# A change to a kernel

A Trainium2 kernel in Tile for eight cores. Each change is traced through the code before it is run; then its result is given, and at the end why.

## The kernel

This version passes the check below.

~~~python
import numpy as np
import ml_dtypes
import concourse.bass as bass
from concourse import mybir
BF = mybir.dt.bfloat16
F32 = mybir.dt.float32
F16 = mybir.dt.float16
U16 = mybir.dt.uint16
I16 = mybir.dt.int16
I32 = mybir.dt.int32
AF = mybir.ActivationFunctionType
ALU = mybir.AluOpType
AX = mybir.AxisListType
CAP = 64
NEG = -30000.0
BIG = 1e30
MEM = 2048.0
def input_shard_spec():
    return {"L0_attn_x": (("core_a", "core_b"), None, None)}
def _const_tables():
    p = np.arange(128)
    q = np.arange(128)
    ident = np.eye(128)
    upper = (p[:, None] < q[None, :]) * (-1.0 / MEM)
    ones = np.ones((128, 128))
    cur = np.where(p[:, None] < q[None, :], 0.0, NEG)
    prev = np.where(p[:, None] >= q[None, :], 0.0, NEG)
    mask_b = np.concatenate([cur, prev, cur, prev], 1)
    pool_mat = (p[:, None] // 16 == np.arange(8)[None, :]) / 16.0
    bd = (p[:, None] % 8 == np.arange(8)[None, :]).astype(np.float32)
    hmask = (p[:, None] // 16 == np.arange(8)[None, :]).astype(np.float32)
    a2 = (p[:, None] // 8 == q[None, :] % 16).astype(np.float32)
    first = np.concatenate([ident, upper, ones, ones * (-1.0 / MEM)], 1)
    common = np.concatenate([mask_b, pool_mat, bd, hmask, a2], 1)
    flags = []
    for hb in range(2):
        halo = prev if hb else np.full((128, 128), NEG)
        mask_a = np.concatenate([halo, cur, prev, cur], 1)
        lm = np.full((64, 512), NEG)
        if hb:
            lm[:32] = 0.0
        tok = np.arange(512)
        lm[32:] = np.where(np.arange(32)[:, None] < tok[None, :] // 16, 0.0, NEG)
        lm2 = np.concatenate([lm, lm], 0)
        flags.append(np.concatenate([mask_a, lm2], 1))
    f = ml_dtypes.bfloat16
    return first.astype(f), common.astype(f), np.stack(flags).astype(f)
def kernel(tc, ins, outs):
    nc = tc.nc
    x_d = ins["L0_attn_x"]
    out_d = outs[0]
    first_np, common_np, flags_np = _const_tables()
    first_d = nc.inline_tensor(first_np, name="const_first")
    common_d = nc.inline_tensor(common_np, name="const_common")
    flags_d = nc.inline_tensor(flags_np, name="const_flags")
    from contextlib import ExitStack
    with ExitStack() as es:
        wp = es.enter_context(tc.sbuf_pool(name="weights", bufs=1))
        sp = es.enter_context(tc.sbuf_pool(name="sb", bufs=1))
        ov = es.enter_context(tc.sbuf_pool(name="overlay", bufs=1))
        pp = es.enter_context(tc.psum_pool(name="ps", bufs=8))
        def bank(dt=F32, name="bank"):
            return pp.tile([128, 512 if dt == F32 else 1024], dt, name=name, tag="bank")
        def T(shape, dt, name, bufs=None):
            if bufs is None:
                return sp.tile(shape, dt, name=name)
            return sp.tile(shape, dt, name=name, bufs=bufs)
        x_own = T([128, 4, 256], BF, "x_own")
        x_prev = sp.tile([128, 4, 256], BF, name="x_prev", tag="xp")
        first = T([128, first_np.shape[1]], BF, "first")
        common = T([128, common_np.shape[1]], BF, "common")
        flags = T([128, flags_np.shape[2]], BF, "flags")
        gw = T([64, 256], BF, "gw")
        gbias = T([128, 64], BF, "gbias")
        wqkv = ov.tile([128, 2, 768], BF, name="wqkv", offset=30720 + 13312)
        rqw = T([128, 2, 64], BF, "rqw")
        rkvw = T([128, 2, 128], BF, "rkvw")
        outw = T([128, 2, 256], BF, "outw")
        wsg = T([128, 2, 128], BF, "wsg")
        wsu = T([128, 2, 128], BF, "wsu")
        wsd = T([128, 256], BF, "wsd")
        pid = nc.sync.partition_id()
        hb = pid % 2
        nc.sync.dma_start(out=x_own[:], in_=x_d[0, bass.ds(hb * 512, 512), :].rearrange("(t p) h -> p t h", p=128))
        nc.scalar.dma_start(out=gw[:], in_=ins["L0_ffn_gate_w"][:, :])
        nc.scalar.dma_start(out=first[:], in_=first_d[:, :])
        nc.scalar.dma_start(out=wqkv[:], in_=ins["L0_attn_qkv_w"].rearrange("(p c) f -> p c f", c=2))
        nc.sync.dma_start(out=gbias[:], in_=ins["L0_ffn_gate_bias"][:].partition_broadcast(128))
        nc.sync.dma_start(out=flags[:], in_=flags_d[bass.ds(hb, 1), :, :].rearrange("o p f -> p (o f)"))
        nc.sync.dma_start(out=common[:], in_=common_d[:, :])
        nc.sync.dma_start(out=x_prev[:], in_=x_d[0, 0:512, :].rearrange("(t p) h -> p t h", p=128))
        wg, wu, wd = [], [], []
        def load_chunk(i):
            if i < 6:
                wg.append(wp.tile([128, 8, 2, 128], BF, name=f"wg{i}"))
                wu.append(wp.tile([128, 8, 2, 128], BF, name=f"wu{i}"))
                wd.append(wp.tile([128, 8, 256], BF, name=f"wd{i}"))
            else:
                base = 16384 if i == 6 else 0
                wg.append(ov.tile([128, 8, 2, 128], BF, name=f"wg{i}", offset=base))
                wu.append(ov.tile([128, 8, 2, 128], BF, name=f"wu{i}", offset=base + 4096))
                wd.append(ov.tile([128, 8, 256], BF, name=f"wd{i}", offset=base + 8192))
            nc.sync.dma_start(out=wg[i][:], in_=ins["L0_ffn_We_gate"][8 * i:8 * i + 8].rearrange("e (p c) f -> p e c f", c=2))
            nc.sync.dma_start(out=wu[i][:], in_=ins["L0_ffn_We_up"][8 * i:8 * i + 8].rearrange("e (p c) f -> p e c f", c=2))
            nc.sync.dma_start(out=wd[i][:], in_=ins["L0_ffn_We_down"][8 * i:8 * i + 8].rearrange("e p h -> p e h"))
        nc.sync.dma_start(out=rqw[:], in_=ins["L0_attn_rq_w"].rearrange("(p c) f -> p c f", c=2))
        nc.sync.dma_start(out=rkvw[:], in_=ins["L0_attn_rkv_w"].rearrange("(p c) f -> p c f", c=2))
        load_chunk(0)
        nc.sync.dma_start(out=wsg[:], in_=ins["L0_ffn_Ws_gate"].rearrange("(p c) f -> p c f", c=2))
        nc.sync.dma_start(out=wsu[:], in_=ins["L0_ffn_Ws_up"].rearrange("(p c) f -> p c f", c=2))
        nc.sync.dma_start(out=wsd[:], in_=ins["L0_ffn_Ws_down"][:, :])
        nc.sync.dma_start(out=outw[:], in_=ins["L0_attn_out_w"].rearrange("(p c) f -> p c f", c=2))
        for i in range(1, 6):
            load_chunk(i)
        o = 0
        def cut(n):
            nonlocal o
            v = common[:, o:o + n]
            o += n
            return v
        ident, upper, ones, nones = [first[:, 128 * i:128 * i + 128] for i in range(4)]
        mask_b, pool_mat, bd, hmask, a2 = cut(512), cut(8), cut(8), cut(8), cut(128)
        mask_a, lmask = flags[:, 0:512], flags[:, 512:1024]
        warm = T([128, 2], F32, "warm")
        nc.vector.memset(warm[:], 0.0)
        nc.scalar.activation(warm[:, 1:2], warm[:, 0:1], AF.Tanh)
        iolo = T([128, 16, 8], F16, "iolo")
        nc.gpsimd.iota(iolo[:], pattern=[[1, 16], [0, 8]], base=0, channel_multiplier=0, allow_small_or_imprecise_dtypes=True)
        iohi = T([128, 4, 64], F16, "iohi")
        nc.gpsimd.iota(iohi[:], pattern=[[16, 4], [0, 64]], base=-2048, channel_multiplier=0, allow_small_or_imprecise_dtypes=True)
        tokid = T([128, 2], F32, "tokid")
        nc.gpsimd.iota(tokid[:], pattern=[[128, 2]], base=0, channel_multiplier=1, allow_small_or_imprecise_dtypes=True)
        io256 = T([128, 256], F16, "io256")
        nc.gpsimd.iota(io256[:], pattern=[[1, 256]], base=0, channel_multiplier=0, allow_small_or_imprecise_dtypes=True)
        wqk = ov.tile([128, 2, 2, 16, 32], BF, name="wqk", offset=30720 + 9216)
        nc.vector.memset(wqk[:], 0.0)
        brow = T([16, 4, 32], BF, "brow")
        nc.vector.memset(brow[:], 0.0)
        routp = T([128, 272], BF, "routp")
        nc.vector.memset(routp[:], 0.0)
        rqp = T([128, 2, 4, 32], BF, "rqp")
        rkp = T([128, 2, 4, 32], BF, "rkp")
        nc.vector.memset(rqp[:], 0.0)
        nc.vector.memset(rkp[:], 0.0)
        vaug = T([128, 5, 16, 18], BF, "vaug")
        nc.vector.memset(vaug[:, :, :, 17], 1.0)
        rvp = T([128, 4, 32], BF, "rvp")
        nc.vector.memset(rvp[:], 0.0)
        gs = T([128, 4, 12], F32, "gs")
        nc.vector.memset(gs[:, :, 8:12], BIG)
        g4 = T([128, 4, 12], F32, "g4")
        idxf = T([128, 2, 264], U16, "idxf")
        nc.vector.memset(idxf[:], 0)
        nc.gpsimd.dma_start(out=brow[0:8, :, 0:16], in_=ins["L0_attn_qkv_b"][0:512].rearrange("(r h d) -> r h d", h=4, d=16))
        nc.gpsimd.dma_start(out=brow[8:9, :, 0:16], in_=ins["L0_attn_rq_b"][:].rearrange("(r h d) -> r h d", h=4, d=16))
        nc.gpsimd.dma_start(out=brow[9:10, :, 0:16], in_=ins["L0_attn_rkv_b"][0:64].rearrange("(r h d) -> r h d", h=4, d=16))
        vbrow = T([1, 16, 17], BF, "vbrow")
        nc.gpsimd.dma_start(out=vbrow[:, :, 0:16], in_=ins["L0_attn_qkv_b"][512:768].rearrange("(r h d) -> r h d", h=16, d=16))
        glb = T([128, 16], BF, "glb")
        grb = T([128, 16], BF, "grb")
        nc.gpsimd.dma_start(out=glb[:], in_=ins["L0_attn_gl_w"].rearrange("d o -> (o d)").partition_broadcast(128))
        nc.gpsimd.dma_start(out=grb[:], in_=ins["L0_attn_gr_w"].rearrange("d o -> (o d)").partition_broadcast(128))
        rvbrow = T([1, 64], BF, "rvbrow")
        nc.gpsimd.dma_start(out=rvbrow[:], in_=ins["L0_attn_rkv_b"][64:128].rearrange("(r d) -> r d", r=1))
        robrow = T([1, 272], BF, "robrow")
        nc.gpsimd.dma_start(out=robrow[:, 0:256], in_=ins["L0_attn_rout_b"][:].rearrange("(r d) -> r d", r=1))
        for h in range(4):
            nc.gpsimd.dma_start(out=routp[32 * h:32 * h + 16, 0:256], in_=ins["L0_attn_rout_w"][16 * h:16 * h + 16, :])
        obrow = T([1, 512], BF, "obrow")
        for b in range(2):
            nc.gpsimd.dma_start(out=obrow[:, 256 * b:256 * b + 256], in_=ins["L0_attn_out_b"][:].rearrange("(r d) -> r d", r=1))
        def ln_stats(src, name):
            st = T([128, 4, 6], F32, name + "_st")
            mv = T([128, 4, 2], F32, name + "_mv")
            for i in range(4):
                nc.vector.bn_stats(out=st[:, i, :], in_=src[:, i, :])
            for i in range(4):
                nc.vector.bn_aggr(out=mv[:, i, :], in_=st[:, i, :])
            rs = T([128, 4], F32, name + "_rs")
            vr = T([128, 4], F32, name + "_vr")
            nc.vector.tensor_scalar(vr[:], mv[:, :, 1], 1e-5, None, op0=ALU.add)
            yi = T([128, 4], I32, name + "_yi")
            nc.vector.tensor_scalar(yi[:], vr[:].bitcast(I32), 1, None, op0=ALU.logical_shift_right)
            y0 = T([128, 4], I32, name + "_y0")
            nc.vector.tensor_scalar(y0[:], yi[:], -1.0, float(0x5F3759DF), op0=ALU.mult, op1=ALU.add)
            y = y0[:].bitcast(F32)
            sq = T([128, 4], F32, name + "_sq")
            for k in range(3):
                nc.vector.tensor_tensor(sq[:], y, y, op=ALU.mult)
                nc.vector.tensor_tensor(sq[:], sq[:], vr[:], op=ALU.mult)
                nc.vector.tensor_scalar(sq[:], sq[:], -0.5, 1.5, op0=ALU.mult, op1=ALU.add)
                nc.vector.tensor_tensor(rs[:], y, sq[:], op=ALU.mult)
                y = rs[:]
            return mv, rs
        def transposes(src, nt, dst, evac):
            for half in range(0, nt, 4):
                n = min(4, nt - half)
                ps = bank(BF, "psT")
                v = ps[:, 0:n * 256].rearrange("p (t c q) -> p t c q", t=n, c=2)
                for t in range(n):
                    for c in range(2):
                        nc.tensor.transpose(v[:, t, c, :], src[:, half + t, :].rearrange("p (h c) -> p h c", c=2)[:, :, c], ident)
                d = dst[:, half * 128:(half + n) * 128, :].rearrange("p (t q) c -> p t c q", q=128)
                for t in range(0, n):
                    evac[t % len(evac)](d[:, t], v[:, t])
        acopy, vcopy = nc.scalar.copy, nc.vector.tensor_copy
        gwT = T([128, 2, 64], BF, "gwT")
        psg = bank(BF, "psg")
        for c in range(2):
            nc.tensor.transpose(psg[:, 64 * c:64 * c + 64], gw[:, :].rearrange("e (h c) -> e h c", c=2)[:, :, c], ident[0:64, 0:64])
        nc.scalar.copy(gwT[:].rearrange("p c e -> p (c e)"), psg[:, 0:128])
        xrT = sp.tile([128, 512, 2], BF, name="xrT", tag="xT2")
        transposes(x_own, 4, xrT, [acopy])
        mv, rs = ln_stats(x_own, "own")
        nm = T([128, 4], F32, "nm")
        nc.vector.tensor_scalar(nm[:], mv[:, :, 0], -1.0, None, op0=ALU.mult)
        hrs = T([128, 4], F32, "hrs")
        nc.vector.tensor_scalar(hrs[:], rs[:], 0.5, None, op0=ALU.mult)
        gb5 = T([128, 64], F32, "gb5")
        nc.vector.tensor_scalar(gb5[:], gbias[:], 0.5, None, op0=ALU.add)
        csum = T([128, 64], F32, "csum")
        psl = bank(F32, "psl")
        for c in range(2):
            nc.tensor.matmul(psl[:, 256:320], ones, gwT[:, c, :], start=(c == 0), stop=(c == 1))
        nc.vector.tensor_copy(csum[:], psl[:, 256:320])
        for i in range(4):
            for c in range(2):
                nc.tensor.matmul(psl[:, 64 * i:64 * i + 64], xrT[:, 128 * i:128 * i + 128, c], gwT[:, c, :], start=(c == 0), stop=(c == 1))
        z = sp.tile([128, 4, 64], F32, name="z", tag="rt", bufs=3)
        th = T([128, 4, 64], F32, "th")
        for i in range(4):
            nc.vector.scalar_tensor_tensor(z[:, i, :], csum[:], nm[:, i:i + 1], psl[:, 64 * i:64 * i + 64], op0=ALU.mult, op1=ALU.add)
            nc.scalar.activation(th[:, i, :], z[:, i, :], AF.Tanh, scale=hrs[:, i:i + 1])
        sb = T([128, 4, 64], F32, "sb")
        for hf in range(2):
            nc.vector.scalar_tensor_tensor(sb[:, 2 * hf:2 * hf + 2], th[:, 2 * hf:2 * hf + 2], 0.5, gb5[:].unsqueeze(1).to_broadcast([128, 2, 64]), op0=ALU.mult, op1=ALU.add)
        nmr = T([128, 4], F32, "nmr")
        nc.vector.tensor_tensor(nmr[:], nm[:], rs[:], op=ALU.mult)
        xn = T([128, 4, 256], BF, "xn")
        for i in range(4):
            nc.scalar.activation(xn[:, i, :], x_own[:, i, :], AF.Identity, bias=nmr[:, i:i + 1], scale=rs[:, i:i + 1])
        xnT = T([128, 512, 2], BF, "xnT")
        transposes(xn, 4, xnT, [acopy])
        g8 = sb[:].rearrange("p t (g j) -> p (t g) j", j=8)
        h1 = T([128, 32, 4], F32, "h1")
        l1 = T([128, 32, 4], F32, "l1")
        nc.vector.tensor_tensor(h1[:], g8[:, :, 0:4], g8[:, :, 4:8], op=ALU.max)
        nc.vector.tensor_tensor(l1[:], g8[:, :, 0:4], g8[:, :, 4:8], op=ALU.min)
        def merge(h, l, n, nm_):
            hh = T([128, 32, n], F32, "hh" + nm_)
            m = T([128, 32, n], F32, "m" + nm_)
            ll = T([128, 32, n], F32, "ll" + nm_)
            nc.vector.tensor_tensor(hh[:], h[:, :, 0:n], h[:, :, n:2 * n], op=ALU.max)
            nc.vector.tensor_tensor(m[:], h[:, :, 0:n], h[:, :, n:2 * n], op=ALU.min)
            nc.vector.tensor_tensor(ll[:], l[:, :, 0:n], l[:, :, n:2 * n], op=ALU.max)
            nc.vector.tensor_tensor(ll[:], ll[:], m[:], op=ALU.max)
            return hh, ll
        h2, l2 = merge(h1, l1, 2, "2")
        h3, l3 = merge(h2, l2, 1, "3")
        nc.vector.tensor_tensor(gs[:, :, 0:8], h3[:].rearrange("p (t g) o -> p t (g o)", t=4), l3[:].rearrange("p (t g) o -> p t (g o)", t=4), op=ALU.add)
        pen = T([128, 4, 12], F32, "pen")
        for i in range(4):
            nc.vector.max(g4[:, i, 0:8], gs[:, i, 0:8])
        nc.vector.memset(g4[:, :, 4:8], BIG)
        for i in range(4):
            nc.vector.match_replace(out=pen[:, i, :], in_to_replace=g4[:, i, 0:8], in_values=gs[:, i, :], imm_value=BIG)
        pen8 = T([128, 32], F32, "pen8")
        nc.vector.tensor_scalar(pen8[:].rearrange("p (t g) -> p t g", t=4), pen[:, :, 0:8], 0.5 * BIG, 0.5, op0=ALU.is_ge, op1=ALU.subtract)
        ms = sp.tile([128, 4, 64], F32, name="ms", tag="rt", bufs=3)
        nc.vector.scalar_tensor_tensor(ms[:].rearrange("p t (g j) -> p (t g) j", j=8), pen8[:].unsqueeze(2).to_broadcast([128, 32, 8]), BIG, sb[:].rearrange("p t (g j) -> p (t g) j", j=8), op0=ALU.mult, op1=ALU.min)
        v8 = T([128, 4, 8], F32, "v8")
        mr = sp.tile([128, 4, 64], F32, name="mr", tag="rt", bufs=3)
        for i in range(4):
            nc.vector.max(v8[:, i, :], ms[:, i, :])
        M2 = T([128, 4, 64], BF, "M2")
        for i in range(4):
            nc.vector.match_replace(out=mr[:, i, :], in_to_replace=v8[:, i, :], in_values=ms[:, i, :], imm_value=BIG)
        nc.vector.tensor_scalar(M2[:], mr[:], 0.5 * BIG, -MEM, op0=ALU.is_ge, op1=ALU.mult)
        psp = bank(F32, "psp")
        nc.tensor.matmul(psp[:, 0:256], upper, M2[:].rearrange("p t e -> p (t e)"), start=True, stop=False)
        for j in (0, 2):
            nc.tensor.matmul(psp[:, 64 * j + 64:64 * j + 128], nones, M2[:, j, :], start=False, stop=(j == 2))
        tt = T([128, 4, 64], I16, "tt")
        nc.vector.tensor_tensor(tt[:], M2[:], psp[:, 0:256].rearrange("p (t e) -> p t e", t=4), op=ALU.add)
        hir = T([128, 4, 64], I16, "hir")
        nc.vector.tensor_scalar(hir[:], tt[:], -16, None, op0=ALU.bitwise_and)
        lo = T([128, 4, 64], I16, "lo")
        nc.vector.tensor_scalar(lo[:], tt[:], 15, None, op0=ALU.bitwise_and)
        ohl = [ov.tile([128, 2, 8, 16, 8], F16, name=f"ohl{f}", offset=16384 + 4096 * f) for f in range(2)]
        ohh = [ov.tile([128, 2, 4, 64], F16, name=f"ohh{f}", offset=16384 + 8192 + 1024 * f) for f in range(2)]
        oht = [ov.tile([128, 2, 4, 64], F16, name=f"oht{f}", offset=16384 + 10240 + 1024 * f) for f in range(2)]
        ohw = [ov.tile([128, 2, 4, 64], F16, name=f"ohw{f}", offset=16384 + 12288 + 1024 * f) for f in range(2)]
        def slots(src, f, nm_):
            psi = bank(F32, "psi" + nm_)
            for g in range(8):
                o_ = psi[:, 32 * g:32 * g + 32].rearrange("p (h e) -> p h e", h=4)
                for t in range(2):
                    nc.tensor.matmul(o_, ohl[f][:, t, g].rearrange("p l e -> p (l e)"), src[:, t, :, 8 * g:8 * g + 8], start=(t == 0), stop=(t == 1))
            mi = T([128, 32, 8], F16, "mi" + nm_)
            nc.vector.tensor_tensor(mi[:], psi[:, 0:256].rearrange("p (g e) -> p g e", e=8), bd.unsqueeze(1).to_broadcast([128, 32, 8]), op=ALU.mult)
            psj = bank(F32, "psj" + nm_)
            nc.tensor.matmul(psj[:, 0:256], a2, mi[:].rearrange("p g e -> p (g e)"), start=True, stop=True)
            return psj
        def by_slot(psj, f, nm_):
            r = T([128, 32], F32, f"bs{nm_}{f}")
            m = T([128, 8, 4, 2, 4], F32, "bsm", bufs=2)
            src = psj[:, 0:256].rearrange("p (g h a b) -> p g a b h", g=8, h=4, a=4)
            for b in range(2):
                nc.vector.tensor_tensor(m[:, :, :, b, :], src[:, :, :, b, :], hmask[:, 4 * b:4 * b + 4].unsqueeze(1).unsqueeze(1).to_broadcast([128, 8, 4, 4]), op=ALU.mult)
            nc.vector.tensor_reduce(out=r[:], in_=m[:].rearrange("p g a b h -> p (g a) (b h)"), op=ALU.add, axis=AX.X)
            return r
        gsz = [4, 15, 15, 15, 15]
        xg = [[], []]
        psjt = []
        for f in range(2):
            t2 = slice(2 * f, 2 * f + 2)
            for t in range(2):
                nc.vector.tensor_tensor(ohh[f][:, t], hir[:, 2 * f + t, :].unsqueeze(1).to_broadcast([128, 4, 64]), iohi[:], op=ALU.is_equal)
                nc.scalar.activation(oht[f][:, t], ohh[f][:, t], AF.Copy, scale=tokid[:, t:t + 1])
            for t in range(2):
                nc.vector.tensor_tensor(ohl[f][:, t], lo[:, 2 * f + t, :].rearrange("p (g e) -> p g e", e=8).unsqueeze(2).to_broadcast([128, 8, 16, 8]), iolo[:].unsqueeze(1).to_broadcast([128, 8, 16, 8]), op=ALU.is_equal)
            psj = slots(oht[f], f, "t")
            psjt.append(psj)
            nc.scalar.copy(idxf[:, f, 0:256].rearrange("p (g e h) -> p g e h", g=8, e=8), psj[:, 0:256].rearrange("p (g h e) -> p g e h", g=8, h=4))
            xsrc = xnT[:, 256 * f:256 * f + 256, :].rearrange("p t c -> p (t c)").bitcast(F32)
            e0 = 0
            for n in gsz:
                k = 64 * n + (2 if n == 4 else 0)
                g_ = sp.tile([128, k], F32, name="xg4" if n == 4 else "xg", tag="xg4" if n == 4 else "xg", bufs=2 if n == 4 else 4)
                nc.gpsimd.indirect_copy(g_[:], xsrc, idxf[:, f, 4 * e0:4 * e0 + (k + 15) // 16], i_know_this_is_slow=True)
                for e in range(n):
                    xg[f].append((g_, 64 * e))
                e0 += n
        ws = sp.tile([128, 4, 64], F32, name="ws", tag="rt", bufs=3)
        sc = sp.tile([128, 4, 64], F32, name="sc", tag="rt", bufs=3)
        nc.vector.tensor_scalar(sc[:], th[:], 0.5, 0.5, op0=ALU.mult, op1=ALU.add)
        nc.vector.tensor_tensor(ws[:], sc[:], M2[:], op=ALU.mult)
        wsum = T([128, 4], F32, "wsum")
        nc.vector.tensor_reduce(out=wsum[:], in_=ws[:], op=ALU.add, axis=AX.X)
        nc.vector.tensor_scalar(wsum[:], wsum[:], -1e-20 * MEM, None, op0=ALU.add)
        wrc = T([128, 4], F32, "wrc")
        nc.vector.reciprocal(wrc[:], wsum[:])
        nc.vector.tensor_scalar(wrc[:], wrc[:], 2.5, None, op0=ALU.mult)
        wsc = T([128, 4, 64], F16, "wsc")
        for i in range(4):
            nc.vector.tensor_scalar(wsc[:, i, :], ws[:, i, :], wrc[:, i:i + 1], None, op0=ALU.mult)
        tslot, wslot = [], []
        for f in range(2):
            for t in range(2):
                nc.vector.tensor_tensor(ohw[f][:, t], ohh[f][:, t], wsc[:, 2 * f + t, :].unsqueeze(1).to_broadcast([128, 4, 64]), op=ALU.mult)
            tslot.append(by_slot(psjt[f], f, "t"))
            wslot.append(by_slot(slots(ohw[f], f, "w"), f, "w"))
        for c in range(2):
            nc.scalar.copy(wqk[:, c, :, :, 0:16].rearrange("p a h d -> p (a h) d"), wqkv[:, c, 0:512].rearrange("p (a d) -> p a d", d=16))
        wv = T([128, 2, 16, 17], BF, "wv")
        tmp = sp.tile([128, 2, 16, 16], F32, name="tmp", tag="tmp")
        for c in range(2):
            src = wqkv[:, c, 512:768].rearrange("p (h d) -> p h d", d=16)
            nc.gpsimd.tensor_copy(wv[:, c, :, 0:16], src)
            nc.gpsimd.tensor_tensor(tmp[:, c], src, glb[:].unsqueeze(1).to_broadcast([128, 16, 16]), op=ALU.mult)
        vgl = T([128, 32], F32, "vgl")
        nc.vector.tensor_reduce(out=vgl[:], in_=tmp[:].rearrange("p c h d -> p (c h) d"), op=ALU.add, axis=AX.X)
        nc.vector.tensor_copy(wv[:, :, :, 16], vgl[:].rearrange("p (c h) -> p c h", c=2))
        tmp1 = sp.tile([1, 16, 16], F32, name="tmp1", tag="tmp")
        vg1 = T([1, 16], F32, "vg1")
        nc.gpsimd.tensor_tensor(tmp1[:], vbrow[:, :, 0:16], glb[0:1, :].unsqueeze(1).to_broadcast([1, 16, 16]), op=ALU.mult)
        nc.vector.tensor_reduce(out=vg1[:], in_=tmp1[:], op=ALU.add, axis=AX.X)
        nc.vector.tensor_copy(vbrow[:, :, 16], vg1[:])
        tmp2 = sp.tile([128, 16, 16], F32, name="tmp2", tag="tmp")
        rg = T([128, 16], F32, "rg")
        nc.gpsimd.tensor_tensor(tmp2[:], routp[:, 0:256].rearrange("p (h d) -> p h d", d=16), grb[:].unsqueeze(1).to_broadcast([128, 16, 16]), op=ALU.mult)
        nc.vector.tensor_reduce(out=rg[:], in_=tmp2[:], op=ALU.add, axis=AX.X)
        nc.vector.tensor_copy(routp[:, 256:272], rg[:])
        tmp3 = sp.tile([1, 16, 16], F32, name="tmp3", tag="tmp")
        rg1 = T([1, 16], F32, "rg1")
        nc.gpsimd.tensor_tensor(tmp3[:], robrow[:, 0:256].rearrange("p (h d) -> p h d", d=16), grb[0:1, :].unsqueeze(1).to_broadcast([1, 16, 16]), op=ALU.mult)
        nc.vector.tensor_reduce(out=rg1[:], in_=tmp3[:], op=ALU.add, axis=AX.X)
        nc.vector.tensor_copy(robrow[:, 256:272], rg1[:])
        nc.gpsimd.tensor_copy(rqp[:, :, :, 0:16], rqw[:].rearrange("p c (h d) -> p c h d", d=16))
        nc.gpsimd.tensor_copy(rkp[:, :, :, 0:16], rkvw[:, :, 0:64].rearrange("p c (h d) -> p c h d", d=16))
        psbias = bank(BF, "psbias")
        nc.tensor.transpose(psbias[:, 0:16], brow[:].rearrange("r h d -> r (h d)"), ident[0:16, 0:16])
        bcol = T([128, 16], F32, "bcol")
        nc.scalar.copy(bcol[:], psbias[:, 0:16])
        bq = T([128, 16], F32, "bq")
        nc.scalar.mul(bq[:], psbias[:, 0:16], 0.25)
        mvp, rsp = ln_stats(x_prev, "prev")
        xnp = T([128, 4, 256], BF, "xnp")
        for i in range(4):
            nc.gpsimd.tensor_scalar(xnp[:, i, :], x_prev[:, i, :], mvp[:, i, 0:1], rsp[:, i:i + 1], op0=ALU.subtract, op1=ALU.mult)
        xhT = T([128, 128, 2], BF, "xhT")
        transposes(xnp[:, 3:4, :], 1, xhT, [acopy])
        pspl = bank(F32, "pspl")
        plv = pspl[:, 0:128].rearrange("p (c l) -> p c l", c=2)
        for c in range(2):
            for i in range(4):
                nc.tensor.matmul(plv[:, c, 8 * i:8 * i + 8], xnp[:, i, :].rearrange("p (h c) -> p h c", c=2)[:, :, c], pool_mat, start=True, stop=True)
                nc.tensor.matmul(plv[:, c, 32 + 8 * i:40 + 8 * i], xn[:, i, :].rearrange("p (h c) -> p h c", c=2)[:, :, c], pool_mat, start=True, stop=True)
        plT = T([128, 2, 2, 64], BF, "plT")
        for d in range(2):
            nc.vector.tensor_copy(plT[:, :, d, :], plv)
        qT = ov.tile([128, 4, 512], BF, name="qT", offset=30720)
        kT = ov.tile([128, 4, 640], BF, name="kT", offset=30720 + 4096)
        for g in range(4):
            ps = bank(F32, "psq")
            for c in range(2):
                nc.tensor.matmul(ps[:], wqk[:, c, 0, 4 * g:4 * g + 4, :], xnT[:, :, c], start=(c == 0), stop=(c == 1))
            nc.scalar.activation(qT[:, g, :], ps[:], AF.Identity, bias=bq[:, g:g + 1], scale=0.25)
            ps = bank(F32, "psk")
            for c in range(2):
                nc.tensor.matmul(ps[:], wqk[:, c, 1, 4 * g:4 * g + 4, :], xnT[:, :, c], start=(c == 0), stop=(c == 1))
            nc.scalar.activation(kT[:, g, 128:640], ps[:], AF.Identity, bias=bcol[:, 4 + g:5 + g])
        ps = bank(F32, "pskh")
        for g in range(4):
            for c in range(2):
                nc.tensor.matmul(ps[:, 128 * g:128 * g + 128], wqk[:, c, 1, 4 * g:4 * g + 4, :], xhT[:, :, c], start=(c == 0), stop=(c == 1))
        nc.vector.tensor_tensor(kT[:, :, 0:128], ps[:].rearrange("p (g k) -> p g k", g=4), bcol[:, 4:8].unsqueeze(2).to_broadcast([128, 4, 128]), op=ALU.add)
        for b in range(5):
            ps = bank(F32, "psv")
            for c in range(2):
                lh = xhT[:, :, c] if b == 0 else xnT[:, 128 * (b - 1):128 * b, c]
                nc.tensor.matmul(ps[:, 0:272], lh, wv[:, c], start=(c == 0), stop=False)
            nc.tensor.matmul(ps[:, 0:272], ones[0:1, :], vbrow[:].rearrange("r h d -> r (h d)"), start=False, stop=True)
            nc.vector.tensor_copy(vaug[:, b, :, 0:17], ps[:, 0:272].rearrange("p (h d) -> p h d", d=17))
        ps = bank(F32, "psrk")
        for c in range(2):
            nc.tensor.matmul(ps[:, 0:64], rkp[:, c], plT[:, c, 0, :], start=(c == 0), stop=(c == 1))
        rkT = T([128, 64], BF, "rkT")
        nc.vector.tensor_scalar(rkT[:], ps[:, 0:64], bcol[:, 9:10], None, op0=ALU.add)
        ps = bank(F32, "psrv")
        for c in range(2):
            nc.tensor.matmul(ps[:, 0:64], plT[:, c].rearrange("p a l -> p (a l)"), rkvw[:, c, 64:128], start=(c == 0), stop=False)
        nc.tensor.matmul(ps[:, 0:64], ones[0:1, :], rvbrow[:], start=False, stop=True)
        nc.vector.tensor_copy(rvp[:, :, 0:16], ps[:, 0:64].rearrange("p (h d) -> p h d", d=16))
        ps = bank(F32, "psrq")
        for c in range(2):
            nc.tensor.matmul(ps[:], rqp[:, c], xnT[:, :, c], start=(c == 0), stop=(c == 1))
        rqT = T([128, 512], BF, "rqT")
        nc.vector.tensor_scalar(rqT[:], ps[:], bcol[:, 8:9], 0.25, op0=ALU.add, op1=ALU.mult)
        pl = []
        for pr in range(2):
            ps = bank(F32, "psls")
            nc.tensor.matmul(ps[:], ident, lmask, start=True, stop=False)
            for hh in range(2):
                h = 2 * pr + hh
                nc.tensor.matmul(ps[64 * hh:64 * hh + 64, :], rkT[32 * h:32 * h + 32, :], rqT[32 * h:32 * h + 32, :], start=False, stop=True, tile_position=(32 * h, 64 * hh))
            t = T([128, 512], BF, f"pl{pr}")
            nc.scalar.activation(t[:], ps[:], AF.Exp)
            pl.append(t)
        psn = bank(F32, "psn")
        psd = bank(F32, "psd")
        for h in range(4):
            hh = h % 2
            nc.tensor.matmul(psn[32 * h:32 * h + 32, :], rvp[64 * hh:64 * hh + 64, h, :], pl[h // 2][64 * hh:64 * hh + 64, :], start=True, stop=True, tile_position=(64 * hh, 32 * h))
            nc.tensor.matmul(psd[32 * h:32 * h + 32, :], ones[64 * hh:64 * hh + 64, 0:32], pl[h // 2][64 * hh:64 * hh + 64, :], start=True, stop=True, tile_position=(64 * hh, 32 * h))
        rden = sp.tile([128, 512], F32, name="rden", tag="tmp")
        nc.vector.tensor_scalar(rden[:], psd[:], 1e-37, None, op0=ALU.max)
        nc.vector.reciprocal(rden[:], rden[:])
        latT = T([128, 512], BF, "latT")
        nc.vector.tensor_tensor(latT[:], psn[:], rden[:], op=ALU.mult)
        P = ov.tile([128, 16, 512], BF, name="P", offset=0)
        loc = sp.tile([128, 4, 16, 16], F32, name="loc", tag="la")
        lgl = T([128, 4, 16], F32, "lgl")
        dn = T([128, 4, 16], F32, "dn")
        for g in range(4):
            pA, pB = [], []
            for (msk, blocks, k) in ((mask_a, ((0, 0, 128, 0), (128, 0, 256, 128), (512, 384, 128, 384)), 0), (mask_b, ((256, 128, 256, 0), (384, 256, 256, 256)), 1)):
                pss = [bank(F32, f"pss{j}") for j in range(4)]
                for j in range(4):
                    nc.tensor.matmul(pss[j][:], ident, msk, start=True, stop=False)
                for bi, (k0, q0, n, o0) in enumerate(blocks):
                    for j in range(4):
                        r = slice(32 * j, 32 * j + 32)
                        nc.tensor.matmul(pss[j][:, o0:o0 + n], kT[r, g, k0:k0 + 128], qT[r, g, q0:q0 + n], start=False, stop=(bi == len(blocks) - 1))
                for j in range(4):
                    t_ = P[:, 8 * (g % 2) + 2 * j + k, :]
                    nc.scalar.activation(t_, pss[j][:], AF.Exp)
                    (pB if k else pA).append(t_)
            psav = bank(F32, "psav")
            av = psav[:, 0:288].rearrange("p (t h d) -> p t h d", t=4, h=4)
            for j in range(4):
                h = 4 * g + j
                a, b = pA[j], pB[j]
                prev_of = [a[:, 0:128], a[:, 256:384], b[:, 128:256], b[:, 384:512]]
                cur_of = [a[:, 128:256], b[:, 0:128], b[:, 256:384], a[:, 384:512]]
                for t in range(4):
                    nc.tensor.matmul(av[:, t, j, :], prev_of[t], vaug[:, t, h, :], start=True, stop=False)
                    nc.tensor.matmul(av[:, t, j, :], cur_of[t], vaug[:, t + 1, h, :], start=False, stop=True)
            nc.vector.tensor_scalar(dn[:, :, 4 * g:4 * g + 4], av[:, :, :, 17], 1e-37, None, op0=ALU.max)
            rd = T([128, 4, 4], F32, "rd", bufs=2)
            nc.vector.reciprocal(rd[:], dn[:, :, 4 * g:4 * g + 4])
            for t in range(4):
                nc.vector.tensor_tensor(loc[:, t, 4 * g:4 * g + 4, :], av[:, t, :, 0:16], rd[:, t, :].unsqueeze(2).to_broadcast([128, 4, 16]), op=ALU.mult)
            nc.vector.tensor_tensor(lgl[:, :, 4 * g:4 * g + 4], av[:, :, :, 16], rd[:], op=ALU.mult)
        load_chunk(6)
        load_chunk(7)
        mixed = sp.tile([128, 4, 256], BF, name="mixed", tag="xp")
        gate = T([128, 4, 16], F32, "gate")
        for t in range(4):
            ps = bank(F32, "psrem")
            nc.tensor.matmul(ps[:, 0:272], latT[:, 128 * t:128 * t + 128], routp[:], start=True, stop=False)
            nc.tensor.matmul(ps[:, 0:272], ones[0:1, :], robrow[:], start=False, stop=True)
            nc.vector.tensor_tensor(gate[:, t, :], lgl[:, t, :], ps[:, 256:272], op=ALU.add)
            nc.scalar.activation(gate[:, t, :], gate[:, t, :], AF.Tanh, scale=0.5)
            nc.vector.tensor_scalar(gate[:, t, :], gate[:, t, :], 0.5, 0.5, op0=ALU.mult, op1=ALU.add)
            rem = ps[:, 0:256].rearrange("p (h d) -> p h d", d=16)
            nc.vector.tensor_tensor(loc[:, t], loc[:, t], rem, op=ALU.subtract)
            nc.vector.tensor_tensor(loc[:, t], loc[:, t], gate[:, t, :].unsqueeze(2).to_broadcast([128, 16, 16]), op=ALU.mult)
            nc.vector.tensor_tensor(mixed[:, t, :].rearrange("p (h d) -> p h d", d=16), loc[:, t], rem, op=ALU.add)
        mixT = sp.tile([128, 512, 2], BF, name="mixT", tag="xT2")
        transposes(mixed, 4, mixT, [vcopy])
        hs = T([128, 512], BF, "hs")
        psg_ = bank(F32, "pssg")
        psu_ = bank(F32, "pssu")
        for c in range(2):
            nc.tensor.matmul(psg_[:], wsg[:, c, :], xnT[:, :, c], start=(c == 0), stop=(c == 1))
        for c in range(2):
            nc.tensor.matmul(psu_[:], wsu[:, c, :], xnT[:, :, c], start=(c == 0), stop=(c == 1))
        ss = T([128, 512], BF, "ss")
        nc.scalar.activation(ss[:], psg_[:], AF.Silu)
        nc.vector.tensor_tensor(hs[:], ss[:], psu_[:], op=ALU.mult)
        ob = T([128, 4, 256], BF, "ob")
        every = ov.tile([128, 2, 8, 2, 256], BF, name="every", offset=30720)
        for f in range(2):
            fin = bank(F32, f"fin{f}")
            nc.tensor.matmul(fin[:], ones[0:1, :], obrow[:], start=True, stop=False)
            for t in range(2):
                nc.tensor.matmul(fin[:, 256 * t:256 * t + 256], hs[:, 256 * f + 128 * t:256 * f + 128 * t + 128], wsd[:], start=False, stop=False)
            for q in range(16):
                psm = bank(F32, "psm")
                for j in range(4):
                    e = 4 * q + j
                    g_, o_ = xg[f][e]
                    xv = g_[:].bitcast(BF).rearrange("p (s c) -> p s c", c=2)
                    for k, w in enumerate((wg, wu)):
                        for c in range(2):
                            nc.tensor.matmul(psm[:, 256 * k + 64 * j:256 * k + 64 * j + 64], w[e // 8][:, e % 8, c, :], xv[:, o_:o_ + 64, c], start=(c == 0), stop=(c == 1))
                s_ = T([128, 256], BF, "s_", bufs=3)
                si = nc.scalar.activation(s_[:], psm[:, 0:256], AF.Silu)
                hm = T([128, 256], BF, "hm", bufs=3)
                nc.vector.tensor_tensor(hm[:], s_[:], psm[:, 256:512], op=ALU.mult)
                psy = bank(F32, "psy")
                for j in range(4):
                    e = 4 * q + j
                    nc.tensor.matmul(psy[64 * (j % 2):64 * (j % 2) + 64, 256 * (j // 2):256 * (j // 2) + 256], hm[:, 64 * j:64 * j + 64], wd[e // 8][:, e % 8, :], start=True, stop=True, tile_position=(0, 64 * (j % 2)))
                ys = T([128, 512], BF, "ys", bufs=4)
                nc.scalar.copy(ys[:], psy[:])
                for b in range(2):
                    pr = 2 * q + b
                    S = T([128, 256], F16, "S", bufs=6)
                    nc.vector.tensor_scalar(S[:], io256[:], tslot[f][:, pr:pr + 1], wslot[f][:, pr:pr + 1], op0=ALU.is_equal, op1=ALU.mult)
                    for t in range(2):
                        nc.tensor.matmul(fin[:, 256 * t:256 * t + 256], S[:, 128 * t:128 * t + 128], ys[:, 256 * b:256 * b + 256], start=False, stop=(q == 15 and b == 1 and t == 1))
                if q == (10 if f == 0 else 0):
                    for t in range(2):
                        for c in range(2):
                            nc.tensor.matmul(fin[:, 256 * t:256 * t + 256], mixT[:, 256 * f + 128 * t:256 * f + 128 * t + 128, c], outw[:, c, :], start=False, stop=False)
            nc.vector.tensor_tensor(ob[:, 2 * f:2 * f + 2, :].rearrange("p t h -> p (t h)"), fin[:], x_own[:, 2 * f:2 * f + 2, :].rearrange("p t h -> p (t h)"), op=ALU.add)
            with tc.collective(replica_groups=[list(range(8))], shared_outs=[every[:, f]], sems=1) as cc:
                (recv,) = cc.sems
                cc.remote_dma_broadcast_einops(every[:, f].rearrange("p r t h -> p r (t h)"), ob[:, 2 * f:2 * f + 2].rearrange("p t h -> p (t h)"), remote_sem=recv, repeat="R p f -> S p R f")
                cc.wait_inc(recv, 16, acquire=[every[:, f]])
            for r in range(8):
                nc.sync.dma_start(out=out_d[r // 2, 512 * (r % 2) + 256 * f:512 * (r % 2) + 256 * f + 256, :].rearrange("(t p) h -> p t h", p=128), in_=every[:, f, r])
~~~

## The check

Each version is built for the chip and then run in the instruction-level simulator with its race detector on. The run must end, and the outputs must be finite and agree with the reference within bounds. A version can fail by a data race, a semaphore race, a deadlock, NaN or inf, wrong values, a read of memory that it has not written, or a refusal by the build. The simulator fills memory that was never written with NaN and refuses most reads of bytes that still belong to an earlier tile. Tile gives a tile its slot at its first write; tiles of one tag take their slots in the order in which the code first writes them, while other ready work may be reordered; a deadlock over slots is found when the kernel is built.

## Change 1, to the kernel above

~~~diff
--- before.py
+++ after.py
@@ -58,9 +58,11 @@
         wp = es.enter_context(tc.sbuf_pool(name="weights", bufs=1))
         sp = es.enter_context(tc.sbuf_pool(name="sb", bufs=1))
         ov = es.enter_context(tc.sbuf_pool(name="overlay", bufs=1))
-        pp = es.enter_context(tc.psum_pool(name="ps", bufs=8))
+        pp = es.enter_context(tc.psum_pool(name="ps", bufs=1))
         def bank(dt=F32, name="bank"):
-            return pp.tile([128, 512 if dt == F32 else 1024], dt, name=name, tag="bank")
+            return pp.tile([128, 512 if dt == F32 else 1024], dt, name=name, tag="bank", bufs=6)
+        def rbank(dt=F32, name="rbank"):
+            return pp.tile([128, 512 if dt == F32 else 1024], dt, name=name, tag="rbank", bufs=2)
         def T(shape, dt, name, bufs=None):
             if bufs is None:
                 return sp.tile(shape, dt, name=name)
@@ -84,8 +86,8 @@
         nc.sync.dma_start(out=x_own[:], in_=x_d[0, bass.ds(hb * 512, 512), :].rearrange("(t p) h -> p t h", p=128))
         nc.scalar.dma_start(out=gw[:], in_=ins["L0_ffn_gate_w"][:, :])
         nc.scalar.dma_start(out=first[:], in_=first_d[:, :])
-        nc.scalar.dma_start(out=wqkv[:], in_=ins["L0_attn_qkv_w"].rearrange("(p c) f -> p c f", c=2))
         nc.sync.dma_start(out=gbias[:], in_=ins["L0_ffn_gate_bias"][:].partition_broadcast(128))
+        nc.sync.dma_start(out=wqkv[:], in_=ins["L0_attn_qkv_w"].rearrange("(p c) f -> p c f", c=2))
         nc.sync.dma_start(out=flags[:], in_=flags_d[bass.ds(hb, 1), :, :].rearrange("o p f -> p (o f)"))
         nc.sync.dma_start(out=common[:], in_=common_d[:, :])
         nc.sync.dma_start(out=x_prev[:], in_=x_d[0, 0:512, :].rearrange("(t p) h -> p t h", p=128))
@@ -136,16 +138,15 @@
         nc.vector.memset(wqk[:], 0.0)
         brow = T([16, 4, 32], BF, "brow")
         nc.vector.memset(brow[:], 0.0)
-        routp = T([128, 272], BF, "routp")
-        nc.vector.memset(routp[:], 0.0)
+        routp = T([64, 272], BF, "routp")
         rqp = T([128, 2, 4, 32], BF, "rqp")
         rkp = T([128, 2, 4, 32], BF, "rkp")
         nc.vector.memset(rqp[:], 0.0)
         nc.vector.memset(rkp[:], 0.0)
         vaug = T([128, 5, 16, 18], BF, "vaug")
         nc.vector.memset(vaug[:, :, :, 17], 1.0)
-        rvp = T([128, 4, 32], BF, "rvp")
-        nc.vector.memset(rvp[:], 0.0)
+        rva = T([128, 4, 17], BF, "rva")
+        nc.vector.memset(rva[:, :, 16], 1.0)
         gs = T([128, 4, 12], F32, "gs")
         nc.vector.memset(gs[:, :, 8:12], BIG)
         g4 = T([128, 4, 12], F32, "g4")
@@ -164,16 +165,17 @@
         nc.gpsimd.dma_start(out=rvbrow[:], in_=ins["L0_attn_rkv_b"][64:128].rearrange("(r d) -> r d", r=1))
         robrow = T([1, 272], BF, "robrow")
         nc.gpsimd.dma_start(out=robrow[:, 0:256], in_=ins["L0_attn_rout_b"][:].rearrange("(r d) -> r d", r=1))
-        for h in range(4):
-            nc.gpsimd.dma_start(out=routp[32 * h:32 * h + 16, 0:256], in_=ins["L0_attn_rout_w"][16 * h:16 * h + 16, :])
+        nc.gpsimd.dma_start(out=routp[:, 0:256], in_=ins["L0_attn_rout_w"][:, :])
         obrow = T([1, 512], BF, "obrow")
         for b in range(2):
             nc.gpsimd.dma_start(out=obrow[:, 256 * b:256 * b + 256], in_=ins["L0_attn_out_b"][:].rearrange("(r d) -> r d", r=1))
-        def ln_stats(src, name):
+        def ln_stats(src, name, after=None):
             st = T([128, 4, 6], F32, name + "_st")
             mv = T([128, 4, 2], F32, name + "_mv")
             for i in range(4):
-                nc.vector.bn_stats(out=st[:, i, :], in_=src[:, i, :])
+                bi = nc.vector.bn_stats(out=st[:, i, :], in_=src[:, i, :])
+                if after is not None:
+                    tc.add_manual_dep(bi.ins, after.ins.name, mybir.DependencyInfo(mybir.DependencyClass.NoSync, mybir.DependencyReason.SCHED_ONLY))
             for i in range(4):
                 nc.vector.bn_aggr(out=mv[:, i, :], in_=st[:, i, :])
             rs = T([128, 4], F32, name + "_rs")
@@ -189,10 +191,10 @@
                 nc.vector.tensor_tensor(sq[:], y, y, op=ALU.mult)
                 nc.vector.tensor_tensor(sq[:], sq[:], vr[:], op=ALU.mult)
                 nc.vector.tensor_scalar(sq[:], sq[:], -0.5, 1.5, op0=ALU.mult, op1=ALU.add)
-                nc.vector.tensor_tensor(rs[:], y, sq[:], op=ALU.mult)
+                li = nc.vector.tensor_tensor(rs[:], y, sq[:], op=ALU.mult)
                 y = rs[:]
-            return mv, rs
-        def transposes(src, nt, dst, evac):
+            return mv, rs, li
+        def transposes(src, nt, dst, evac, bank=bank):
             for half in range(0, nt, 4):
                 n = min(4, nt - half)
                 ps = bank(BF, "psT")
@@ -205,13 +207,13 @@
                     evac[t % len(evac)](d[:, t], v[:, t])
         acopy, vcopy = nc.scalar.copy, nc.vector.tensor_copy
         gwT = T([128, 2, 64], BF, "gwT")
-        psg = bank(BF, "psg")
+        psg = rbank(BF, "psg")
         for c in range(2):
             nc.tensor.transpose(psg[:, 64 * c:64 * c + 64], gw[:, :].rearrange("e (h c) -> e h c", c=2)[:, :, c], ident[0:64, 0:64])
         nc.scalar.copy(gwT[:].rearrange("p c e -> p (c e)"), psg[:, 0:128])
         xrT = sp.tile([128, 512, 2], BF, name="xrT", tag="xT2")
-        transposes(x_own, 4, xrT, [acopy])
-        mv, rs = ln_stats(x_own, "own")
+        transposes(x_own, 4, xrT, [acopy], rbank)
+        mv, rs, li_own = ln_stats(x_own, "own")
         nm = T([128, 4], F32, "nm")
         nc.vector.tensor_scalar(nm[:], mv[:, :, 0], -1.0, None, op0=ALU.mult)
         hrs = T([128, 4], F32, "hrs")
@@ -219,7 +221,7 @@
         gb5 = T([128, 64], F32, "gb5")
         nc.vector.tensor_scalar(gb5[:], gbias[:], 0.5, None, op0=ALU.add)
         csum = T([128, 64], F32, "csum")
-        psl = bank(F32, "psl")
+        psl = rbank(F32, "psl")
         for c in range(2):
             nc.tensor.matmul(psl[:, 256:320], ones, gwT[:, c, :], start=(c == 0), stop=(c == 1))
         nc.vector.tensor_copy(csum[:], psl[:, 256:320])
@@ -276,7 +278,7 @@
         for i in range(4):
             nc.vector.match_replace(out=mr[:, i, :], in_to_replace=v8[:, i, :], in_values=ms[:, i, :], imm_value=BIG)
         nc.vector.tensor_scalar(M2[:], mr[:], 0.5 * BIG, -MEM, op0=ALU.is_ge, op1=ALU.mult)
-        psp = bank(F32, "psp")
+        psp = rbank(F32, "psp")
         nc.tensor.matmul(psp[:, 0:256], upper, M2[:].rearrange("p t e -> p (t e)"), start=True, stop=False)
         for j in (0, 2):
             nc.tensor.matmul(psp[:, 64 * j + 64:64 * j + 128], nones, M2[:, j, :], start=False, stop=(j == 2))
@@ -291,27 +293,24 @@
         oht = [ov.tile([128, 2, 4, 64], F16, name=f"oht{f}", offset=16384 + 10240 + 1024 * f) for f in range(2)]
         ohw = [ov.tile([128, 2, 4, 64], F16, name=f"ohw{f}", offset=16384 + 12288 + 1024 * f) for f in range(2)]
         def slots(src, f, nm_):
-            psi = bank(F32, "psi" + nm_)
+            psi = rbank(F32, "psi" + nm_)
             for g in range(8):
                 o_ = psi[:, 32 * g:32 * g + 32].rearrange("p (h e) -> p h e", h=4)
                 for t in range(2):
                     nc.tensor.matmul(o_, ohl[f][:, t, g].rearrange("p l e -> p (l e)"), src[:, t, :, 8 * g:8 * g + 8], start=(t == 0), stop=(t == 1))
             mi = T([128, 32, 8], F16, "mi" + nm_)
             nc.vector.tensor_tensor(mi[:], psi[:, 0:256].rearrange("p (g e) -> p g e", e=8), bd.unsqueeze(1).to_broadcast([128, 32, 8]), op=ALU.mult)
-            psj = bank(F32, "psj" + nm_)
+            psj = rbank(F32, "psj" + nm_)
             nc.tensor.matmul(psj[:, 0:256], a2, mi[:].rearrange("p g e -> p (g e)"), start=True, stop=True)
             return psj
-        def by_slot(psj, f, nm_):
+        def by_slot(src, f, nm_):
             r = T([128, 32], F32, f"bs{nm_}{f}")
-            m = T([128, 8, 4, 2, 4], F32, "bsm", bufs=2)
-            src = psj[:, 0:256].rearrange("p (g h a b) -> p g a b h", g=8, h=4, a=4)
-            for b in range(2):
-                nc.vector.tensor_tensor(m[:, :, :, b, :], src[:, :, :, b, :], hmask[:, 4 * b:4 * b + 4].unsqueeze(1).unsqueeze(1).to_broadcast([128, 8, 4, 4]), op=ALU.mult)
-            nc.vector.tensor_reduce(out=r[:], in_=m[:].rearrange("p g a b h -> p (g a) (b h)"), op=ALU.add, axis=AX.X)
+            m = T([128, 32, 8], F16, "bsm", bufs=2)
+            nc.vector.tensor_tensor(m[:], src.rearrange("p (a k) -> p a k", k=8), hmask.unsqueeze(1).to_broadcast([128, 32, 8]), op=ALU.mult)
+            nc.vector.tensor_reduce(out=r[:], in_=m[:], op=ALU.add, axis=AX.X)
             return r
         gsz = [4, 15, 15, 15, 15]
         xg = [[], []]
-        psjt = []
         for f in range(2):
             t2 = slice(2 * f, 2 * f + 2)
             for t in range(2):
@@ -320,7 +319,6 @@
             for t in range(2):
                 nc.vector.tensor_tensor(ohl[f][:, t], lo[:, 2 * f + t, :].rearrange("p (g e) -> p g e", e=8).unsqueeze(2).to_broadcast([128, 8, 16, 8]), iolo[:].unsqueeze(1).to_broadcast([128, 8, 16, 8]), op=ALU.is_equal)
             psj = slots(oht[f], f, "t")
-            psjt.append(psj)
             nc.scalar.copy(idxf[:, f, 0:256].rearrange("p (g e h) -> p g e h", g=8, e=8), psj[:, 0:256].rearrange("p (g h e) -> p g e h", g=8, h=4))
             xsrc = xnT[:, 256 * f:256 * f + 256, :].rearrange("p t c -> p (t c)").bitcast(F32)
             e0 = 0
@@ -348,8 +346,11 @@
         for f in range(2):
             for t in range(2):
                 nc.vector.tensor_tensor(ohw[f][:, t], ohh[f][:, t], wsc[:, 2 * f + t, :].unsqueeze(1).to_broadcast([128, 4, 64]), op=ALU.mult)
-            tslot.append(by_slot(psjt[f], f, "t"))
-            wslot.append(by_slot(slots(ohw[f], f, "w"), f, "w"))
+            tslot.append(by_slot(idxf[:, f, 0:256], f, "t"))
+            wl = T([128, 256], F16, "wl", bufs=1)
+            psj = slots(ohw[f], f, "w")
+            nc.scalar.copy(wl[:].rearrange("p (g e h) -> p g e h", g=8, e=8), psj[:, 0:256].rearrange("p (g h e) -> p g e h", g=8, h=4))
+            wslot.append(by_slot(wl[:], f, "w"))
         for c in range(2):
             nc.scalar.copy(wqk[:, c, :, :, 0:16].rearrange("p a h d -> p (a h) d"), wqkv[:, c, 0:512].rearrange("p (a d) -> p a d", d=16))
         wv = T([128, 2, 16, 17], BF, "wv")
@@ -366,9 +367,9 @@
         nc.gpsimd.tensor_tensor(tmp1[:], vbrow[:, :, 0:16], glb[0:1, :].unsqueeze(1).to_broadcast([1, 16, 16]), op=ALU.mult)
         nc.vector.tensor_reduce(out=vg1[:], in_=tmp1[:], op=ALU.add, axis=AX.X)
         nc.vector.tensor_copy(vbrow[:, :, 16], vg1[:])
-        tmp2 = sp.tile([128, 16, 16], F32, name="tmp2", tag="tmp")
-        rg = T([128, 16], F32, "rg")
-        nc.gpsimd.tensor_tensor(tmp2[:], routp[:, 0:256].rearrange("p (h d) -> p h d", d=16), grb[:].unsqueeze(1).to_broadcast([128, 16, 16]), op=ALU.mult)
+        tmp2 = sp.tile([64, 16, 16], F32, name="tmp2", tag="tmp")
+        rg = T([64, 16], F32, "rg")
+        nc.gpsimd.tensor_tensor(tmp2[:], routp[:, 0:256].rearrange("p (h d) -> p h d", d=16), grb[0:64, :].unsqueeze(1).to_broadcast([64, 16, 16]), op=ALU.mult)
         nc.vector.tensor_reduce(out=rg[:], in_=tmp2[:], op=ALU.add, axis=AX.X)
         nc.vector.tensor_copy(routp[:, 256:272], rg[:])
         tmp3 = sp.tile([1, 16, 16], F32, name="tmp3", tag="tmp")
@@ -384,7 +385,7 @@
         nc.scalar.copy(bcol[:], psbias[:, 0:16])
         bq = T([128, 16], F32, "bq")
         nc.scalar.mul(bq[:], psbias[:, 0:16], 0.25)
-        mvp, rsp = ln_stats(x_prev, "prev")
+        mvp, rsp, _ = ln_stats(x_prev, "prev", li_own)
         xnp = T([128, 4, 256], BF, "xnp")
         for i in range(4):
             nc.gpsimd.tensor_scalar(xnp[:, i, :], x_prev[:, i, :], mvp[:, i, 0:1], rsp[:, i:i + 1], op0=ALU.subtract, op1=ALU.mult)
@@ -431,7 +432,7 @@
         for c in range(2):
             nc.tensor.matmul(ps[:, 0:64], plT[:, c].rearrange("p a l -> p (a l)"), rkvw[:, c, 64:128], start=(c == 0), stop=False)
         nc.tensor.matmul(ps[:, 0:64], ones[0:1, :], rvbrow[:], start=False, stop=True)
-        nc.vector.tensor_copy(rvp[:, :, 0:16], ps[:, 0:64].rearrange("p (h d) -> p h d", d=16))
+        nc.vector.tensor_copy(rva[:, :, 0:16], ps[:, 0:64].rearrange("p (h d) -> p h d", d=16))
         ps = bank(F32, "psrq")
         for c in range(2):
             nc.tensor.matmul(ps[:], rqp[:, c], xnT[:, :, c], start=(c == 0), stop=(c == 1))
@@ -448,16 +449,21 @@
             nc.scalar.activation(t[:], ps[:], AF.Exp)
             pl.append(t)
         psn = bank(F32, "psn")
-        psd = bank(F32, "psd")
+        la = psn[:, 0:272].rearrange("p (t h d) -> p t h d", t=4, h=4)
         for h in range(4):
             hh = h % 2
-            nc.tensor.matmul(psn[32 * h:32 * h + 32, :], rvp[64 * hh:64 * hh + 64, h, :], pl[h // 2][64 * hh:64 * hh + 64, :], start=True, stop=True, tile_position=(64 * hh, 32 * h))
-            nc.tensor.matmul(psd[32 * h:32 * h + 32, :], ones[64 * hh:64 * hh + 64, 0:32], pl[h // 2][64 * hh:64 * hh + 64, :], start=True, stop=True, tile_position=(64 * hh, 32 * h))
-        rden = sp.tile([128, 512], F32, name="rden", tag="tmp")
-        nc.vector.tensor_scalar(rden[:], psd[:], 1e-37, None, op0=ALU.max)
-        nc.vector.reciprocal(rden[:], rden[:])
-        latT = T([128, 512], BF, "latT")
-        nc.vector.tensor_tensor(latT[:], psn[:], rden[:], op=ALU.mult)
+            for t in range(4):
+                nc.tensor.matmul(la[:, t, h, :], pl[h // 2][64 * hh:64 * hh + 64, 128 * t:128 * t + 128], rva[64 * hh:64 * hh + 64, h, :], start=True, stop=True, tile_position=(64 * hh, 0))
+        ldn = T([128, 4, 4], F32, "ldn")
+        nc.vector.tensor_scalar(ldn[:], la[:, :, :, 16], 1e-37, None, op0=ALU.max)
+        nc.vector.reciprocal(ldn[:], ldn[:])
+        lat = T([128, 4, 64], BF, "lat")
+        nc.vector.tensor_tensor(lat[:].rearrange("p t (h d) -> p (t h) d", d=16), la[:, :, :, 0:16].rearrange("p t h d -> p (t h) d"), ldn[:].rearrange("p t h -> p (t h)").unsqueeze(2).to_broadcast([128, 16, 16]), op=ALU.mult)
+        pslt = bank(BF, "pslt")
+        for t in range(4):
+            nc.tensor.transpose(pslt[0:64, 128 * t:128 * t + 128], lat[:, t, :], ident)
+        latT = T([64, 512], BF, "latT")
+        nc.vector.tensor_copy(latT[:], pslt[0:64, 0:512])
         P = ov.tile([128, 16, 512], BF, name="P", offset=0)
         loc = sp.tile([128, 4, 16, 16], F32, name="loc", tag="la")
         lgl = T([128, 4, 16], F32, "lgl")
@@ -522,7 +528,7 @@
         ob = T([128, 4, 256], BF, "ob")
         every = ov.tile([128, 2, 8, 2, 256], BF, name="every", offset=30720)
         for f in range(2):
-            fin = bank(F32, f"fin{f}")
+            fin = rbank(F32, f"fin{f}")
             nc.tensor.matmul(fin[:], ones[0:1, :], obrow[:], start=True, stop=False)
             for t in range(2):
                 nc.tensor.matmul(fin[:, 256 * t:256 * t + 256], hs[:, 256 * f + 128 * t:256 * f + 128 * t + 128], wsd[:], start=False, stop=False)
~~~

### Trace

1. Hunks in order.
- PSUM pool: one tag of eight slots becomes `bank` with `bufs=6` and `rbank` with `bufs=2`.
- The `wqkv` load moves from the scalar queue to sync.
- `routp` goes to [64,272] without memset and is loaded by one DMA; `rvp` becomes `rva` [128,4,17] with a ones column.
- `ln_stats` gains `after` and returns `li`; it adds scheduling edges.
- `transposes` takes a `bank` argument.
- `psg`, the first `psT`, `psl`, `psp`, `psi`, `psj` and `fin` go to `rbank`.
- `by_slot` reads SBUF (`idxf`, and the new `wl`) in place of PSUM `psj`; `psjt` is gone.
- `tmp2`, `rg` and `grb` shrink to 64 rows.
- Latent attention: `psn` now holds tokens on partitions, 4x4x17 columns; `psd` and `rden` are gone; `ldn`, `lat`, `pslt` and `latT` [64,512] are new.

2. PSUM total. The tags need 6 + 2 slots, each of one 2 KiB bank ([128,512] F32 or [128,1024] BF). That is 8 banks, exactly the memory. It fits.

3. Can `rbank` with two slots deadlock? The first writes run psg, psT, psl, psp, psi(t0), psj(t0), psi(t1), psj(t1), psi(w0), psj(w0), psi(w1), psj(w1), fin0, fin1. First trips: psg is freed by the `gwT` copy and psT by four `acopy`s. psl then takes psg's slot and psp takes psT's; psl's last readers are the `z` operations, which precede M2. Middle: psi(t0) waits for psl and psj(t0) for psp. psj(t0) is freed by the `idxf` copy, since `by_slot` no longer reads it. psi(t1) takes psi(t0)'s slot after `mi`. Last: fin0 takes the slot of psi(w1) and fin1 that of psj(w1), whose readers are `mi` and the `wl` copy. No reader of an older tile depends on a newer one of the tag.

4. Does `bank` with six slots stall? In the attention loop four `pss` of mask_a are followed by four of mask_b, then `psav`. Each `pss` is freed by its Exp into `P`, which waits on no later bank. In the expert loop psm and psy alternate, while fin no longer occupies a slot here. `psg_` and `psu_` are held together, two of six. It progresses.

5. `by_slot` indexing. `idxf` holds position 32g + 4e + h. With e = 2a + b this is 32g + 8a + 4b + h, so `"p (a k) -> p a k"` gives row 4g + a and k = 4b + h. The old code multiplied by `hmask[:, 4 * b:4 * b + 4]` at h, the same mask element. The first (0,0,0), a middle one (g=3, a=2, b=1, h=1: 96+16+4+1 = 117 = 8*14+5) and the last 255 = 8*31+7 agree. Token ids reach at most 255, exact in U16 and F16. The weights are one F16 value times ones summed with zeros, so `wl` in F16 is exact. `tensor_reduce` writes F32.

6. Who writes these bytes first? `idxf[:, f, 0:256]` is written by the scalar copy before `by_slot` in code order. `wl` is fully written, 8*8*4 = 256 elements; with `bufs=1` the f=1 copy waits for f=0's multiply, which waits on nothing later. `bsm` has two slots and is drained by each reduce.

7. The `wqkv` move changes the issuing queue only; its readers are traced by Tile through the tile. The region 44032 to 47104 is apart from `wqk`, which ends at 44032.

8. The manual dependency: prev's `bn_stats` on own's last multiply. Nothing in own's statistics needs prev, so neither direction makes a cycle. The call passes no `reason` text; whether the builder requires it is not in the printed lines.

9. `routp` without memset: the DMA fills rows 0..63, columns 0..255, and `rg` fills 256..271 on 64 rows. The matmul `latT[:, 128 * t:...]`, `routp[:]` has K = 64 on both sides. Row 16h + d of `rout_w` meets row 16h + d of `latT`, as `lat` is laid out `(h d)`. All is written.

10. New values. `rva` columns 0..15 come from psrv, column 16 from the memset. Per head and token tile, la is [128,17]: numerators and the denominator. The clamp 1e-37 leaves zero numerators as zero when hb is 0. Merging `t h` needs step 4*17 = 68, which is t's step. `lat` to `pslt` is BF to BF, 512 columns on 64 partitions, evacuated by the vector engine. Values agree. Each la output is one `start=True` matmul, so the bank-wide clearing of written bits loses nothing.

11. Which row tiles write `psn`? The matmul is `la[:, t, h, :], pl[h // 2][64 * hh:64 * hh + 64, ...]` at `tile_position=(64 * hh, 0)`. Trips: h=0, t=0..3 run on array rows 0..63 into columns 17*(4t). Then h=1, t=0 runs on rows 64..127 into column 17. h=2 returns to rows 0..63, h=3 to rows 64..127. Every output covers 128 partitions, all four quadrants, of one bank (272*4 = 1088 bytes).

12. Is the pair (h=0, t=3) and (h=1, t=0) ordered in time? Both are on TensorE, so no semaphore separates them. The Trainium skill's TensorE page says matmuls on different row groups run concurrently, starting about 4 ns apart, and its PSUM page says different row tiles may not access one bank at the same time, and that two such writes of one tiling mode into one bank and quadrant raise a collision. Disjoint columns do not help, as the conflict is by bank and quadrant. Tile gives two TensorE instructions queue order only, which does not cover row tiles.

13. Was this present before? The removed lines used `tile_position=(64 * hh, 32 * h)` with output rows 32h..32h+31, so each head had its own quadrant. `psls` uses (32h, 64hh) with separate halves, and the scores give each row group its own `pss[j]`. The new block is the only place where different row tiles of one tiling mode share quadrants of one bank. Three boundaries occur: h 0 to 1, 1 to 2, 2 to 3.

14. Remaining places. The `psrem` pair (K=64, then K=1) both begin at array row 0, so they share a row group. `fin` stays accumulated in one bank with `start=True` once. SBUF use shrinks on balance.

15. Weighing. Slots, indices and values close. The open fault is step 12: unordered writes by row tiles 0 and 64 into `psn`, on every schedule that keeps the code's order. The forecast is a PSUM bank conflict reported as a race; the doubt is whether the detector models concurrent row tiles.

Verdict before the run: it fails with a data race (chance of passing: 27 in 100).

### Result

The version failed with a data race.

~~~text
concourse.bass_interp.WorkerRaceCondition: Worker process crashed during simulation: 1 (exit code 1), 2 (exit code 1), 3 (exit code 1), 4 (exit code 1), 5 (exit code 1), 6 (exit code 1), 7 (exit code 1), 8 (exit code 1)
Worker 1 raised bass_rust.PsumBankConflict: PSUM bank conflict (core 0): PE WRITE(psn_730) and the earlier PE WRITE(psn_730) both use PSUM bank 7, partitions 0-31, and nothing orders them: the earlier instruction is PE instruction #352 and engine PE is only synchronized with PE instructions through #340. PSUM collision: two Tensor Engine matmuls from different row tiles (stationary operands at SBUF partitions 0 and 64, tiling mode 64x128) write the same PSUM bank quadrant (partitions 0-127 and 0-127) without ordering. The PE array runs different row tiles of one tiling mode concurrently; on tr [cut]
Prior Instruction I-734 :  PE Matmult out=[dt.float32@psn_730_set+204:[[512, 128], [1, 17]]] in=[dt.bfloat16@rva_194_set:[[68, 64], [1, 17]], dt.bfloat16@pl0_722_set+384:[[512, 64], [1, 128]]] start_tensor_calc=True stop_tensor_calc=True tile_size=(64, 128) tile_position=(0, 0) ldweights=False  layer=timed_kernel
Current Instruction I-735 :  PE Matmult out=[dt.float32@psn_730_set+17:[[512, 128], [1, 17]]] in=[dt.bfloat16@rva_194_set+4369:[[68, 64], [1, 17]], dt.bfloat16@pl0_722_set+32768:[[512, 64], [1, 128]]] start_tensor_calc=True stop_tensor_calc=True tile_size=(64, 128) tile_position=(64, 0) ldweights=False  layer=timed_kernel
Prior Instruction Traceback:
File "kernel.py", line 456, in kernel
nc.tensor.matmul(la[:, t, h, :], pl[h // 2][64 * hh:64 * hh + 64, 128 * t:128 * t + 128], rva[64 * hh:64 * hh + 64, h, :], start=True, stop=True, tile_position=(64 * hh, 0))
~~~

## Why change 1 failed

Another version passed the same check. Against the failing version:

~~~diff
--- before.py
+++ after.py
@@ -448,17 +448,18 @@
             t = T([128, 512], BF, f"pl{pr}")
             nc.scalar.activation(t[:], ps[:], AF.Exp)
             pl.append(t)
-        psn = bank(F32, "psn")
-        la = psn[:, 0:272].rearrange("p (t h d) -> p t h d", t=4, h=4)
-        for h in range(4):
-            hh = h % 2
-            for t in range(4):
-                nc.tensor.matmul(la[:, t, h, :], pl[h // 2][64 * hh:64 * hh + 64, 128 * t:128 * t + 128], rva[64 * hh:64 * hh + 64, h, :], start=True, stop=True, tile_position=(64 * hh, 0))
-        ldn = T([128, 4, 4], F32, "ldn")
-        nc.vector.tensor_scalar(ldn[:], la[:, :, :, 16], 1e-37, None, op0=ALU.max)
-        nc.vector.reciprocal(ldn[:], ldn[:])
         lat = T([128, 4, 64], BF, "lat")
-        nc.vector.tensor_tensor(lat[:].rearrange("p t (h d) -> p (t h) d", d=16), la[:, :, :, 0:16].rearrange("p t h d -> p (t h) d"), ldn[:].rearrange("p t h -> p (t h)").unsqueeze(2).to_broadcast([128, 16, 16]), op=ALU.mult)
+        latv = lat[:].rearrange("p t (r k d) -> p t r k d", r=2, k=2)
+        for hh in range(2):
+            psn = bank(F32, f"psn{hh}")
+            la = psn[:, 0:136].rearrange("p (t r d) -> p t r d", t=4, r=2)
+            for r in range(2):
+                for t in range(4):
+                    nc.tensor.matmul(la[:, t, r, :], pl[r][64 * hh:64 * hh + 64, 128 * t:128 * t + 128], rva[64 * hh:64 * hh + 64, 2 * r + hh, :], start=True, stop=True, tile_position=(64 * hh, 0))
+            ldn = T([128, 4, 2], F32, f"ldn{hh}")
+            nc.vector.tensor_scalar(ldn[:], la[:, :, :, 16], 1e-37, None, op0=ALU.max)
+            nc.vector.reciprocal(ldn[:], ldn[:])
+            nc.vector.tensor_tensor(latv[:, :, :, hh, :], la[:, :, :, 0:16], ldn[:].unsqueeze(3).to_broadcast([128, 4, 2, 16]), op=ALU.mult)
         pslt = bank(BF, "pslt")
         for t in range(4):
             nc.tensor.transpose(pslt[0:64, 128 * t:128 * t + 128], lat[:, t, :], ident)
~~~

The new latent block puts all four heads into one bank: `la = psn[:, 0:272]`, with each matmul at `tile_position=(64 * hh, 0)`. Heads 0 and 2 have operands starting at partition 0, heads 1 and 3 at 64. Each output covers 128 partitions.

The message names the first crossing. I-734 writes offset 204 = 3*68, which is h=0, t=3, on row tile 0. I-735 writes offset 17, which is h=1, t=0, on row tile 64. Both are PE instructions on PSUM bank 7, and "engine PE is only synchronized with PE instructions through #340" while the earlier one is #352. Nothing waits between them. Separate columns do not help, since the conflict is per bank and quadrant.

The repair gives each row tile its own tile, `psn = bank(F32, f"psn{hh}")`, with `hh` as the outer loop. All eight matmuls of one `psn{hh}` (two `r`, four `t`) start at the same row. Two live tiles never share a bank, so this cures the conflict.

The chip has the same limit: the Trainium skill's PSUM page reports that two TensorE writes from different row tiles of one tiling mode into one bank and quadrant raise error 1004 at four or more fp32 columns per matmul. Here there are 17. Not run on a chip.

The trace in hindsight. The forecast was right. Steps 11 to 13 decided it: step 12 named the very pair, "(h=0, t=3) and (h=1, t=0)", that the message prints as I-734 and I-735, and dismissed disjoint columns.

Step 7 holds: "The region 44032 to 47104 is apart from `wqk`, which ends at 44032". `wqk` starts at 30720 + 9216 = 39936 and holds 2*2*16*32 BF elements, 4096 bytes, so its end at 44032 is right; the `wqkv` start, 30720 + 13312 = 44032, also holds, and its size 2*768*2 = 3072 gives 47104. The step therefore stands after recounting. Step 1 is false in one detail, which did not matter: `grb` does not shrink to 64 rows. Its tile stays [128, 16], and only its read is cut, `grb[0:64, :]`.

Step 15's doubt, whether the detector models concurrent row tiles, is settled: it does. Step 8 left the absent `reason` text open; this build got past it.

To carry over. When matmuls are regrouped so that several write one PSUM tile, list each one's row tile (operand start partition), tiling mode and output quadrants: different row tiles of one tiling mode sharing a bank and quadrant need separate banks or quadrants, a wait or an explicit drain, because TensorE queue order does not cover them.
